# A change to a kernel

A Trainium2 kernel in Tile for eight cores. Each change is traced through the code before it is run; then its result is given, and at the end why.

## The inputs

From the reference program:

~~~python
kernel_name = 'mk_decoder_postln_d1_seqx_r4_24ba00'
~~~

The reference program's inputs, by name, type and shape, before any split over the cores:

~~~text
x: bfloat16 [8, 256, 256]
ctx_1024: bfloat16 [8, 256, 256]
L0_attn_W_kv: bfloat16 [256, 64]
L0_attn_g_kv: bfloat16 [64]
L0_attn_W_kdec: bfloat16 [64, 256]
L0_attn_W_vdec: bfloat16 [64, 256]
L0_attn_W_q: bfloat16 [256, 128]
L0_attn_W_qdec: bfloat16 [128, 256]
L0_attn_W_krope: bfloat16 [256, 512]
L0_attn_W_qrope: bfloat16 [128, 512]
L0_attn_W_o: bfloat16 [256, 256]
L0_xattn_W: bfloat16 [256, 256]
L0_xattn_b: bfloat16 [256]
L0_ffn_Wg: bfloat16 [256, 8]
L0_ffn_bg: bfloat16 [8]
L0_ffn_W1: bfloat16 [8, 256, 1024]
L0_ffn_b1: bfloat16 [8, 1024]
L0_ffn_W2: bfloat16 [8, 1024, 256]
L0_ffn_b2: bfloat16 [8, 256]
~~~

## The kernel

This version passes the check below.

~~~python
import numpy as np
import ml_dtypes
import concourse.bass as bass
import concourse.tile as tile
from concourse import mybir
from concourse.libnrt import PhysicalAddress, get_dma_mask_from_physical, logical_to_physical_core_id
BF = mybir.dt.bfloat16
F32 = mybir.dt.float32
F16 = mybir.dt.float16
I32 = mybir.dt.int32
U32 = mybir.dt.uint32
AF = mybir.ActivationFunctionType
OP = mybir.AluOpType
AX = mybir.AxisListType
ET = mybir.EngineType
CORES = ("core_a", "core_b", "hbm")
def input_shard_spec():
    return {"x": (CORES, None, None), "ctx_1024": (CORES, None, None)}
def _tables():
    inv = 1.0 / 10000.0 ** (np.arange(0, 32, 2, dtype=np.float32) / 32)
    fr = np.outer(np.arange(256, dtype=np.float32), inv)
    cos = np.cos(np.concatenate([fr, fr], -1)).T
    sin = np.sin(np.concatenate([fr, fr], -1)).T.copy()
    sin[:16] *= -1
    cos, sin = np.tile(cos, (4, 1)), np.tile(sin, (4, 1))
    rope = np.concatenate([cos, sin], 1).reshape(128, 2, 2, 128).transpose(0, 2, 1, 3).reshape(128, 512)
    return [rope.astype(ml_dtypes.bfloat16)]
def kernel(tc, ins, outs):
    nc = tc.nc
    PE, ACT, DVE, POOL, SP = nc.tensor, nc.scalar, nc.vector, nc.gpsimd, nc.sync
    ctx_ = []
    def open_(g):
        p = g.__enter__()
        ctx_.append(g)
        return p
    sb = open_(tc.sbuf_pool(name="sb", bufs=1))
    wk = open_(tc.sbuf_pool(name="wk", bufs=3))
    pb = open_(tc.psum_pool(name="pb", bufs=2))
    po = open_(tc.psum_pool(name="po", bufs=3))
    pj = open_(tc.psum_pool(name="pj", bufs=1))
    def big(dt=F32):
        return pb.tile([128, 2, 512] if dt == F32 else [128, 2, 1024], dt, tag="big", name="big")
    def small(dt=F32):
        return po.tile([128, 512] if dt == F32 else [128, 1024], dt, tag="small", name="small")
    (c_rope,) = [nc.inline_tensor(m, name="ctab%d" % i) for i, m in enumerate(_tables())]
    def load(eng, name, shape, src):
        t = sb.tile(shape, BF, name=name)
        eng.dma_start(out=t[:], in_=src)
        return t
    def kp(w):
        return ins[w].rearrange("(k p) n -> p k n", p=128)
    sched = tc.manual_schedule()
    sched.__enter__()
    ACT.preload_act_table_set("natural_log_exp_and_others")
    wz = sb.tile([128, 512], BF, name="wz")
    DVE.memset(wz[:], 0.0)
    onest = sb.tile([128, 128], BF, name="onest")
    DVE.memset(onest[:], 1.0)
    identt = sb.tile([128, 128], BF, name="identt")
    maskt = sb.tile([128, 128], BF, name="maskt")
    lowert = sb.tile([128, 128], BF, name="lowert")
    ident, lower, ones = identt[:], lowert[:], onest[:]
    POOL.affine_select(ident, ones, [[-1, 128]], OP.is_equal, 0.0, base=0, channel_multiplier=1)
    POOL.affine_select(maskt[:], wz[:, 0:128], [[1, 128]], OP.is_ge, -1e30, base=0, channel_multiplier=-1)
    x_sb = load(SP, "x_sb", [128, 2, 256], ins["x"][0].rearrange("(t p) d -> p t d", p=128))
    wkv = sb.tile([128, 2, 128], BF, name="wkv")
    DVE.memset(wkv[:], 0.0)
    SP.dma_start(out=wkv[:, :, 0:64], in_=kp("L0_attn_W_kv"))
    wq = load(SP, "wq", [128, 2, 128], kp("L0_attn_W_q"))
    wqr = load(SP, "wqr", [128, 1, 512], kp("L0_attn_W_qrope"))
    wkr = load(SP, "wkr", [128, 2, 512], kp("L0_attn_W_krope"))
    w1r = load(SP, "w1r", [8, 1024], ins["L0_ffn_W1"][:, 0, :])
    wqd = load(POOL, "wqd", [128, 256], ins["L0_attn_W_qdec"][:, :])
    wkd = load(POOL, "wkd", [64, 256], ins["L0_attn_W_kdec"][:, :])
    gkv = sb.tile([128, 1], BF, name="gkv")
    DVE.memset(gkv[:], 0.0)
    POOL.dma_start(out=gkv[0:64, :], in_=ins["L0_attn_g_kv"].rearrange("(p o) -> p o", o=1))
    wqdP = sb.tile([128, 16, 32], BF, name="wqdP")
    wkdP = sb.tile([128, 16, 32], BF, name="wkdP")
    DVE.memset(wqdP[:], 0.0)
    DVE.memset(wkdP[:], 0.0)
    POOL.tensor_copy(wqdP[:, :, 0:16], wqd[:].rearrange("p (h i) -> p h i", i=16))
    POOL.tensor_copy(wkdP[0:64, :, 0:16], wkd[:].rearrange("p (h i) -> p h i", i=16))
    xb = load(POOL, "xb", [128, 256], ins["L0_xattn_b"][:].partition_broadcast(128))
    b2 = load(POOL, "b2", [8, 256], ins["L0_ffn_b2"][:, :])
    wg = load(POOL, "wg", [128, 2, 8], kp("L0_ffn_Wg"))
    bg = load(POOL, "bg", [1, 8], ins["L0_ffn_bg"].rearrange("(o n) -> o n", o=1))
    w1n = sb.tile([8, 1024], BF, name="w1n")
    w1d = nc.dram_tensor("w1d", [8, 1024], BF)
    rope = load(SP, "rope", [128, 2, 2, 128], c_rope.rearrange("p (t c n) -> p t c n", t=2, c=2))
    wvd = sb.tile([128, 256], BF, name="wvd")
    DVE.memset(wvd[:], 0.0)
    SP.dma_start(out=wvd[0:64, :], in_=ins["L0_attn_W_vdec"][:, :])
    c_sb = load(SP, "c_sb", [128, 2, 256], ins["ctx_1024"][0].rearrange("(t p) d -> p t d", p=128))
    wo = load(SP, "wo", [128, 2, 256], kp("L0_attn_W_o"))
    xw = load(SP, "xw", [128, 2, 256], kp("L0_xattn_W"))
    pm32 = sb.tile([128, 2], F32, name="pm32")
    DVE.tensor_reduce(pm32[:], ident.rearrange("p (a b j) -> p b a j", b=2, j=16), AX.XY, OP.add)
    epsk = sb.tile([128, 1], F32, name="epsk")
    DVE.memset(epsk[:], 1e-6)
    epsl = sb.tile([128, 1], F32, name="epsl")
    DVE.memset(epsl[:], 1e-5)
    vaug = sb.tile([128, 2, 16, 17], BF, name="vaug")
    DVE.memset(vaug[:, :, :, 16:17], 1.0)
    caug = sb.tile([128, 2, 16, 17], BF, name="caug")
    DVE.memset(caug[:, :, :, 16:17], 1.0)
    w1 = sb.tile([128, 8, 2, 1024], BF, name="w1")
    w2 = sb.tile([128, 8, 8, 256], BF, name="w2")
    def load_w1(e):
        if e < 8:
            SP.dma_start(out=w1[:, e], in_=ins["L0_ffn_W1"][e].rearrange("(k p) f -> p k f", p=128))
    def load_w2(e):
        if e < 8:
            SP.dma_start(out=w2[:, e], in_=ins["L0_ffn_W2"][e].rearrange("(j p) d -> p j d", p=128))
    load_w1(0)
    load_w1(1)
    def shift_w1(e):
        POOL.dma_start(out=w1[:, e], in_=w1d[e].partition_broadcast(128).unsqueeze(1).to_broadcast([128, 2, 1024]), accum_op=OP.add)
        SP.dma_start(out=w1[0:1, e, 0], in_=ins["L0_ffn_b1"][e].rearrange("(o n) -> o n", o=1))
        load_w1(e + 4)
        load_w2(e + 2)
    def transposed(dst_of, src, evac):
        ps = small(BF)
        for k in range(2):
            PE.transpose(ps[:, k * 128:k * 128 + 128], src[:, k * 128:k * 128 + 128], ident)
        evac(dst_of, ps[:, 0:256].rearrange("p (k n) -> p k n", k=2))
    def vcopy(d, s):
        DVE.tensor_copy(d, s)
    def acopy(d, s):
        ACT.copy(d, s)
    xT = sb.tile([128, 2, 256], BF, name="xT")
    junkp = pj.tile([128, 512], F32, name="junkp")
    def fill(n, w=512):
        for _ in range(n):
            PE.matmul(junkp[:, 0:w], wz[:, 0:128], wz[:, 0:w], start=True, stop=True)
    fill(5)
    transposed(xT[:, :, 0:128], x_sb[:, 0], acopy)
    transposed(xT[:, :, 128:256], x_sb[:, 1], vcopy)
    def rot(w, k, name):
        r = sb.tile([128, k, 512], BF, name=name)
        wv = w[:].rearrange("p k (h s i) -> p (k h) s i", s=2, i=16)
        rv = r[:].rearrange("p k (h s i) -> p (k h) s i", s=2, i=16)
        DVE.tensor_copy(rv[:, :, 0, :], wv[:, :, 1, :])
        DVE.tensor_copy(rv[:, :, 1, :], wv[:, :, 0, :])
        return r
    fill(1)
    pkt = big()
    pk = pkt[:, 0, 0:256]
    for k in range(2):
        PE.matmul(pk, wkv[:, k], xT[:, k], start=(k == 0), stop=(k == 1))
    pq = small()
    for k in range(2):
        PE.matmul(pq[:, 0:256], wq[:, k], xT[:, k], start=(k == 0), stop=(k == 1))
    sq = sb.tile([128, 256], BF, name="sq")
    ACT.activation(sq[:], pk, AF.Square)
    qcT = sb.tile([128, 256], BF, name="qcT")
    wqrR = rot(wqr, 1, "wqrR")
    DVE.tensor_copy(qcT[:], pq[:, 0:256])
    wkrR = rot(wkr, 2, "wkrR")
    pm = big()
    PE.matmul(pm[:, 0, 0:256], ones, sq[:], start=True, stop=True)
    fill(1)
    lnr = sb.tile([128, 256], F32, name="lnr")
    ACT.activation(lnr[:], pm[:, 0, 0:256], AF.Ln, bias=epsk[:], scale=1.0 / 64)
    rinv = sb.tile([128, 256], F32, name="rinv")
    ACT.activation(rinv[:], lnr[:], AF.Exp, scale=-0.5)
    kvT = sb.tile([128, 256], BF, name="kvT")
    SC1 = float(1.0 / np.sqrt(48.0))
    qkR = [sb.tile([128, 4, 2, 128], BF, name="qkR%d" % t) for t in range(2)]
    qkC = [sb.tile([128, 4, 2, 128], BF, name="qkC%d" % t) for t in range(2)]
    def unit_mm(t, g):
        ts = slice(t * 128, t * 128 + 128)
        gs = slice(g * 128, g * 128 + 128)
        ps = small()
        for i in range(2):
            for k in range(2):
                PE.matmul(ps[:, i * 256 + 128:i * 256 + 256], (wkrR if i else wkr)[:, k, gs], xT[:, k, ts],
                          start=(k == 0), stop=(k == 1))
        for i in range(2):
            PE.matmul(ps[:, i * 256:i * 256 + 128], (wqrR if i else wqr)[:, 0, gs], qcT[:, ts], start=True, stop=True)
        return ps
    def unit_raw(ps):
        raw = wk.tile([128, 512], BF, name="roperaw")
        ACT.copy(raw[:], ps[:])
        return raw
    def unit_rope(t, g, raw, via_act):
        if via_act:
            raw = unit_raw(raw)
        tmp = wk.tile([128, 512], BF, name="ropetmp")
        DVE.tensor_tensor(tmp[:].rearrange("p (c a n) -> p c a n", c=2, a=2), raw[:].rearrange("p (c a n) -> p c a n", c=2, a=2),
                          rope[:, t].unsqueeze(2).to_broadcast([128, 2, 2, 128]), OP.mult)
        return lambda: DVE.tensor_tensor(qkR[t][:, g].rearrange("p a n -> p (a n)"), tmp[:, 0:256], tmp[:, 256:512], OP.add)
    def unit(t, g, via_act):
        return unit_rope(t, g, unit_mm(t, g), via_act)
    def content(t, gp):
        ts = slice(t * 128, t * 128 + 128)
        pc = small()
        for gi in range(2):
            g = 2 * gp + gi
            o = pc[:, gi * 256:gi * 256 + 256]
            PE.matmul(o[:, 0:128], wqdP[:, 4 * g:4 * g + 4, :].rearrange("p h i -> p (h i)"), qcT[:, ts], start=True, stop=True)
            PE.matmul(o[:, 128:256], wkdP[:, 4 * g:4 * g + 4, :].rearrange("p h i -> p (h i)"), kvT[:, ts], start=True, stop=True)
        ACT.copy(qkC[t][:, 2 * gp:2 * gp + 2].rearrange("p b c n -> p (b c n)"), pc[:])
    def values(t):
        pv = small()
        PE.matmul(pv[:, 0:256], kvT[:, t * 128:t * 128 + 128], wvd[:], start=True, stop=True)
        ACT.copy(vaug[:, t, :, 0:16], pv[:, 0:256].rearrange("p (h i) -> p h i", i=16))
    def self_scores(t, todo):
        w = 128 * (t + 1) * len(todo[0][1])
        tiles = [big() for _ in todo]
        for ps, (rp, gps) in zip(tiles, todo):
            nm = 128 * len(gps)
            for ri in range(2):
                PE.matmul(ps[:, ri, 0:nm], ident, maskt[:].unsqueeze(1).to_broadcast([128, len(gps), 128]), start=True, stop=False)
        gps = todo[0][1]
        for kb in range(t, -1, -1):
            for gi, g in enumerate(gps):
                c0 = (gi + len(gps) * (kb != t)) * 128
                for src, first in ((qkC, True), (qkR, False)):
                    for ps, (rp, _) in zip(tiles, todo):
                        for ri in range(2):
                            r = 32 * (2 * rp + ri)
                            PE.matmul(ps[:, ri, c0:c0 + 128], src[kb][r:r + 32, g, 1, :], src[t][r:r + 32, g, 0, :],
                                      start=first and kb != t, stop=not first and (kb != t or gi == len(gps) - 1))
        res = []
        for ps, (rp, gps) in zip(tiles, todo):
            P = wk.tile([128, 2, w], BF, name="P%d" % t, bufs=4)
            ACT.activation(P[:], ps[:, :, 0:w], AF.Exp, scale=SC1)
            res.append((rp, gps, P))
        return res
    def self_av(t, o, rp, gps, P):
        nb = t + 1
        for ri in range(2):
            for gi, g in enumerate(gps):
                h = 4 * g + 2 * rp + ri
                for kb in range(nb):
                    c0 = (gi + len(gps) * (kb != t)) * 128
                    PE.matmul(o[:, h * 17:h * 17 + 17], P[:, ri, c0:c0 + 128], vaug[:, kb, h, :], start=(kb == 0), stop=(kb == nb - 1))
    rec = sb.tile([128, 4, 16], F32, name="rec")
    x1b = sb.tile([128, 2, 256], BF, name="x1b")
    x1T = sb.tile([128, 2, 256], BF, name="x1T")
    x2b = sb.tile([128, 2, 256], BF, name="x2b")
    x2T = sb.tile([128, 2, 256], BF, name="x2T")
    def ln_stats(z):
        st = wk.tile([128, 6], F32, name="st")
        DVE.bn_stats(st[:], z)
        mv = wk.tile([128, 2], F32, name="mv")
        DVE.bn_aggr(mv[:], st[:])
        return mv
    def ln_rstd(mv):
        rs = wk.tile([128, 1], F32, name="rs")
        ACT.activation(rs[:], mv[:, 1:2], AF.Ln, bias=epsl[:], scale=1.0)
        rs2 = wk.tile([128, 1], F32, name="rs2")
        ACT.activation(rs2[:], rs[:], AF.Exp, scale=-0.5)
        return rs2
    def ln_apply(out, z, mv, rs2):
        DVE.tensor_scalar(out, z, mv[:, 0:1], rs2[:], OP.subtract, OP.mult)
    def post(t, which, o):
        w, res, dst, dstT = ((wo, x_sb, x1b, x1T), (xwT, x1b, x2b, x2T))[which]
        ov = o[:, 0:272].rearrange("p (h i) -> p h i", i=17)
        rc = rec[:, 2 * which + t, :]
        DVE.reciprocal(rc.unsqueeze(2), ov[:, :, 16:17])
        att = wk.tile([128, 256], BF, name="att")
        DVE.tensor_tensor(att[:].rearrange("p (h i) -> p h i", i=16), ov[:, :, 0:16],
                          rc.unsqueeze(2).to_broadcast([128, 16, 16]), OP.mult)
        yield
        attT = wk.tile([128, 2, 128], BF, name="attT")
        transposed(attT[:], att[:], vcopy)
        yield
        pz = small()
        PE.matmul(pz[:, 0:256], ident, res[:, t], start=True, stop=False)
        if which:
            PE.matmul(pz[:, 0:256], ident, xb[:], start=False, stop=False)
        for k in range(2):
            PE.matmul(pz[:, 0:256], attT[:, k], w[:, k], start=False, stop=(k == 1))
        mv = ln_stats(pz[:, 0:256])
        yield
        rs2 = ln_rstd(mv)
        ln_apply(dst[:, t], pz[:, 0:256], mv, rs2)
        yield
        transposed(dstT[:, :, t * 128:t * 128 + 128], dst[:, t], vcopy)
        yield
    def x_scores(t, g, rp):
        ps = big()
        for par in range(2):
            for kb in range(2):
                c0 = (par * 2 + kb) * 128
                for ri in range(2):
                    r = 32 * (2 * rp + ri)
                    PE.matmul(ps[:, ri, c0:c0 + 128], ctxM[par][r:r + 32, g, kb * 128:kb * 128 + 128],
                              x1T[r:r + 32, g, t * 128:t * 128 + 128], start=True, stop=True)
        P = wk.tile([128, 2, 512], BF, name="Px", bufs=4)
        ACT.activation(P[:], ps[:], AF.Exp, scale=0.25)
        return P
    def x_av(t, o, g, rp, P):
        for ri in range(2):
            for par in range(2):
                h = 8 * g + 2 * (2 * rp + ri) + par
                for kb in range(2):
                    c0 = (par * 2 + kb) * 128
                    PE.matmul(o[:, h * 17:h * 17 + 17], P[:, ri, c0:c0 + 128], caug[:, kb, h, :], start=(kb == 0), stop=(kb == 1))
    ctxM = [sb.tile([128, 2, 256], BF, name="ctxM%d" % i) for i in range(2)]
    xwT = sb.tile([128, 2, 256], BF, name="xwT")
    b2T = sb.tile([128, 2, 8], F32, name="b2T")
    ctxT = sb.tile([128, 2, 256], BF, name="ctxT")
    every = [sb.tile([128, 8, 256], BF, name="every%d" % t) for t in range(2)]
    def prep_ctx():
        for t in range(2):
            transposed(ctxT[:, :, t * 128:t * 128 + 128], c_sb[:, t], vcopy)
        for i in range(2):
            POOL.tensor_scalar(ctxM[i][:], ctxT[:], pm32[:, i:i + 1], None, OP.mult)
    def prep_misc():
        for t in range(2):
            transposed(xwT[:, :, t * 128:t * 128 + 128], xw[:, t], vcopy)
        pbt = small(BF)
        for k in range(2):
            PE.transpose(pbt[:, k * 8:k * 8 + 8], b2[:, k * 128:k * 128 + 128], ident[0:8, 0:8])
        DVE.tensor_copy(b2T[:], pbt[:, 0:16].rearrange("p (k e) -> p k e", k=2))
    iota5 = sb.tile([128, 512], F16, name="iota5")
    iota8 = sb.tile([128, 8], F32, name="iota8")
    mx = sb.tile([128, 2, 8], F32, name="mx")
    ix = sb.tile([128, 2, 8], U32, name="ix")
    oh = sb.tile([128, 2, 2, 2, 8], BF, name="oh")
    ohs = sb.tile([128, 2, 2, 8], BF, name="ohs")
    eg0 = sb.tile([128, 8], BF, name="eg0")
    dl = sb.tile([128, 2], F32, name="dl")
    wts = sb.tile([128, 2, 2], F32, name="wts")
    ee = sb.tile([128, 2], F32, name="ee")
    e1 = sb.tile([128, 2], F32, name="e1")
    junk = sb.tile([128, 2], F32, name="junk")
    def route(t):
        pg = small()
        for k in range(2):
            PE.matmul(pg[:, 0:8], x2T[:, k, t * 128:t * 128 + 128], wg[:, k], start=(k == 0), stop=False)
        PE.matmul(pg[:, 0:8], ones[0:1, :], bg[:], start=False, stop=True)
        DVE.max(mx[:, t], pg[:, 0:8])
        DVE.max_index(ix[:, t], mx[:, t], pg[:, 0:8])
        if t:
            DVE.tensor_tensor(dl[:], mx[:, :, 1], mx[:, :, 0], OP.subtract)
            ACT.activation(ee[:], dl[:], AF.Exp)
            ACT.activation(junk[:], ee[:], AF.Gelu)
        ixb = ix[:, t, 0:2].unsqueeze(2).to_broadcast([128, 2, 8])
        i8b = iota8[:].unsqueeze(1).to_broadcast([128, 2, 8])
        DVE.tensor_tensor(oh[:, t, 0], i8b, ixb, OP.is_equal)
        DVE.tensor_tensor(oh[:, t, 1], i8b, ixb, OP.is_gt)
    def route_sums(t):
        DVE.tensor_tensor(ohs[:, t], oh[:, t, :, 0], oh[:, t, :, 1], OP.add)
        if t == 0:
            DVE.tensor_tensor(eg0[:], ohs[:, 0, 0], ohs[:, 0, 1], OP.add)
    okc = sb.tile([128, 64], F32, name="okc")
    okd = sb.tile([128, 64], F32, name="okd")
    okb = sb.tile([128, 64], BF, name="okb")
    oki = sb.tile([1, 1], I32, name="oki")
    def softmax_check():
        rf = rec[:].rearrange("p a h -> p (a h)")
        POOL.tensor_scalar(okc[:], rf, 1e-30, None, OP.is_ge)
        POOL.tensor_scalar(okd[:], rf, 1e30, None, OP.is_le)
        POOL.tensor_tensor(okb[:], okc[:], okd[:], OP.mult)
    def softmax_flag():
        pf = small()
        PE.matmul(pf[:, 0:64], ones, okb[:], start=True, stop=True)
        DVE.tensor_reduce(oki[:], pf[0:1, 0:64], AX.X, OP.min)
    def load_flag():
        return nc.values_load(oki[0:1, 0:1], min_val=0, max_val=128,
                              skip_runtime_bounds_check_because="count of rows in range")
    def safe_attention():
        qk = sb.tile([128, 2, 2, 4, 2, 128], BF, name="sfqk")
        for t in range(2):
            DVE.tensor_copy(qk[:, 0, t], qkC[t][:])
            DVE.tensor_copy(qk[:, 1, t], qkR[t][:])
        mk = sb.tile([128, 3, 128], BF, name="sfmk")
        DVE.memset(mk[:, 0], 0.0)
        DVE.tensor_copy(mk[:, 1], maskt[:])
        DVE.memset(mk[:, 2], -1e30)
        def at(ap, i):
            return ap[:, bass.ds(i, 1)].rearrange("p a n -> p (a n)")
        mrow = sb.tile([128, 8], F32, name="sfmr")
        def head(which, t, h, o):
            n = 8 if which else 4
            scale = 0.25 if which else SC1
            g, mr = h // n, mrow[:, bass.ds(h % n, 1)]
            qm = wk.tile([128, 2, 128], BF, name="sfq", bufs=1)
            ps = big()
            if which:
                DVE.tensor_scalar(qm[:, 0], x1T[:, bass.ds(g, 1), bass.ds(t * 128, 128)].rearrange("p a n -> p (a n)"), mr, None, OP.mult)
                PE.matmul(ps[:, 0, 0:256], qm[:, 0], at(ctxT[:], g), start=True, stop=True)
            else:
                for c in range(2):
                    q = qk[:, c, bass.ds(t, 1), bass.ds(g, 1), 0, :].rearrange("p a b n -> p (a b n)")
                    DVE.tensor_scalar(qm[:, c], q, mr, None, OP.mult)
                for kb in range(2):
                    d = ps[:, 0, kb * 128:kb * 128 + 128]
                    PE.matmul(d, at(mk[:], 1 - t + kb), ident, start=True, stop=False)
                    for c in range(2):
                        PE.matmul(d, qm[:, c], at(qk[:, c, kb, :, 1, :], g), start=False, stop=(c == 1))
            m = wk.tile([128, 1], F32, name="sfm", bufs=1)
            DVE.tensor_reduce(m[:], ps[:, 0, 0:256], AX.X, OP.max)
            DVE.tensor_scalar(m[:], m[:], -scale, None, OP.mult)
            P = wk.tile([128, 256], BF, name="sfP", bufs=1)
            ACT.activation(P[:], ps[:, 0, 0:256], AF.Exp, bias=m[:], scale=scale)
            pt = big(BF)
            for kb in range(2):
                PE.transpose(pt[:, 0, kb * 128:kb * 128 + 128], P[:, kb * 128:kb * 128 + 128], ident)
            PT = wk.tile([128, 2, 128], BF, name="sfPT", bufs=1)
            DVE.tensor_copy(PT[:], pt[:, 0, 0:256].rearrange("p (k n) -> p k n", n=128))
            for kb in range(2):
                PE.matmul(o[:, bass.ds(h * 17, 17)], PT[:, kb], at((caug if which else vaug)[:, kb], h), start=(kb == 0), stop=(kb == 1))
        for which in range(2):
            w, res, dst, dstT = ((wo, x_sb, x1b, x1T), (xwT, x1b, x2b, x2T))[which]
            n = 8 if which else 4
            DVE.tensor_reduce(mrow[:, 0:n], ident.rearrange("p (r j) -> p r j", r=n), AX.X, OP.add)
            with tc.For_i(0, 2) as t:
                o = small()
                with tc.For_i(0, 16) as h:
                    head(which, t, h, o)
                ov = o[:, 0:272].rearrange("p (h i) -> p h i", i=17)
                rc = wk.tile([128, 16], F32, name="sfrc", bufs=1)
                DVE.reciprocal(rc[:].unsqueeze(2), ov[:, :, 16:17])
                att = wk.tile([128, 256], BF, name="att")
                DVE.tensor_tensor(att[:].rearrange("p (h i) -> p h i", i=16), ov[:, :, 0:16],
                                  rc[:].unsqueeze(2).to_broadcast([128, 16, 16]), OP.mult)
                attT = wk.tile([128, 2, 128], BF, name="attT")
                transposed(attT[:], att[:], vcopy)
                pz = small()
                rt = wk.tile([128, 256], BF, name="sfr", bufs=1)
                DVE.tensor_copy(rt[:], at(res[:], t))
                PE.matmul(pz[:, 0:256], ident, rt[:], start=True, stop=False)
                if which:
                    PE.matmul(pz[:, 0:256], ident, xb[:], start=False, stop=False)
                for k in range(2):
                    PE.matmul(pz[:, 0:256], attT[:, k], w[:, k], start=False, stop=(k == 1))
                mv = ln_stats(pz[:, 0:256])
                z = wk.tile([128, 256], BF, name="sfz", bufs=1)
                ln_apply(z[:], pz[:, 0:256], mv, ln_rstd(mv))
                DVE.tensor_copy(at(dst[:], t), z[:])
                transposed(dstT[:, :, bass.ds(t * 128, 128)], z[:], vcopy)
    G01, G23 = (0, 1), (2, 3)
    jobs = [(g, rp) for g in range(2) for rp in range(2)]
    P0, P1, X0, X1 = [], [], [], []
    def s0(*todo):
        P0.extend(self_scores(0, todo))
    def s1(rp, gps):
        P1.extend(self_scores(1, [(rp, gps)]))
    def xs(t, i):
        (X0, X1)[t].append(jobs[i] + (x_scores(t, *jobs[i]),))
    DVE.tensor_scalar(w1n[:], w1r[:], -1.0, None, OP.mult)
    SP.dma_start(out=w1d[:, :], in_=w1n[:])
    load_w1(2)
    load_w1(3)
    load_w2(0)
    load_w2(1)
    DVE.scalar_tensor_tensor(kvT[:], pk, gkv[:, 0:1], rinv[:], OP.mult, OP.mult)
    POOL.affine_select(lower, ones, [[1, 128]], OP.is_gt, 0.0, base=0, channel_multiplier=-1)
    POOL.iota(iota5[:], [[1, 512]], base=0, channel_multiplier=0, allow_small_or_imprecise_dtypes=True)
    POOL.iota(iota8[:], [[1, 8]], base=0, channel_multiplier=0, allow_small_or_imprecise_dtypes=True)
    a0 = unit(0, 0, False)
    a1 = unit(0, 1, True)
    a0(), a1()
    content(0, 0)
    a0 = unit(0, 2, False)
    a1 = unit(0, 3, True)
    a0(), a1()
    s0((0, G01), (1, G01))
    a0 = unit(1, 0, False)
    psu = unit_mm(1, 1)
    content(0, 1)
    a1 = unit_rope(1, 1, psu, True)
    a0(), a1()
    content(1, 0)
    s0((0, G23), (1, G23))
    values(0)
    a0 = unit(1, 2, False)
    psu = unit_mm(1, 3)
    a0()
    raw = unit_raw(psu)
    s1(0, G01)
    POOL.tensor_copy(caug[:, :, :, 0:16], c_sb[:].rearrange("p t (h i) -> p t h i", i=16))
    for t in range(2):
        POOL.memset(every[t][:, 1:8], 0.0)
    shift_w1(0)
    shift_w1(1)
    prep_ctx()
    o0 = small()
    for a in P0:
        self_av(0, o0, *a)
    content(1, 1)
    p00 = post(0, 0, o0)
    next(p00)
    unit_rope(1, 3, raw, False)()
    s1(1, G01)
    next(p00)
    s1(0, G23)
    values(1)
    next(p00)
    o1 = small()
    self_av(1, o1, *P1[0])
    next(p00)
    s1(1, G23)
    self_av(1, o1, *P1[1])
    fill(2)
    next(p00)
    self_av(1, o1, *P1[2])
    self_av(1, o1, *P1[3])
    xs(0, 0)
    p01 = post(1, 0, o1)
    next(p01)
    xs(0, 1)
    fill(2)
    next(p01)
    prep_misc()
    for e in range(2, 6):
        shift_w1(e)
    xs(0, 2)
    next(p01)
    q0 = small()
    x_av(0, q0, *X0[0])
    next(p01)
    fill(1)
    xs(0, 3)
    x_av(0, q0, *X0[1])
    fill(2)
    next(p01)
    x_av(0, q0, *X0[2])
    xs(1, 0)
    x_av(0, q0, *X0[3])
    p10 = post(0, 1, q0)
    next(p10)
    xs(1, 1)
    fill(2)
    xs(1, 2)
    next(p10)
    q1 = small()
    x_av(1, q1, *X1[0])
    fill(1)
    xs(1, 3)
    x_av(1, q1, *X1[1])
    next(p10)
    fill(1)
    x_av(1, q1, *X1[2])
    fill(1)
    x_av(1, q1, *X1[3])
    p11 = post(1, 1, q1)
    next(p11)
    softmax_check()
    next(p10)
    fill(1)
    next(p11)
    next(p10)
    next(p11)
    softmax_flag()
    route(0)
    fill(2)
    next(p11)
    route_sums(0)
    fill(3)
    safe = load_flag()
    next(p11)
    with tc.If(safe < 128, preferred_fallthrough_block=True, name="safe"):
        safe_attention()
        route(0)
        route_sums(0)
    route(1)
    route_sums(1)
    fill(3)
    x2g = sb.tile([128, 2, 128], BF, name="x2g")
    POOL.memset(x2g[:, :, 0:1], 1.0)
    POOL.tensor_copy(x2g[:, :, 1:128], x2b[:, :, 1:128])
    pr = small()
    gt1 = ohs[:, 1, 1].unsqueeze(1).to_broadcast([128, 2, 8])
    PE.matmul(pr[:, 0:16], ones, ohs[:, 0].rearrange("p a e -> p (a e)"), start=True, stop=False)
    PE.matmul(pr[:, 0:16], ones, ohs[:, 1].rearrange("p a e -> p (a e)"), start=False, stop=True)
    pos = pr[:, 16:32].rearrange("p (t e) -> p t e", t=2)
    PE.matmul(pos, ones, gt1, start=True, stop=False)
    PE.matmul(pos[:, 0], lower, ohs[:, 0, 0], start=False, stop=False)
    PE.matmul(pos[:, 0], ones, ohs[:, 0, 1], start=False, stop=False)
    PE.matmul(pos[:, 1], lower, ohs[:, 1, 0], start=False, stop=False)
    PE.matmul(pos[:, 1], ones, eg0[:], start=False, stop=True)
    fill(3)
    DVE.tensor_scalar(e1[:], ee[:], 1.0, None, OP.add)
    DVE.reciprocal(wts[:, 0], e1[:])
    DVE.tensor_tensor(wts[:, 1], wts[:, 0], ee[:], OP.mult)
    cnti = sb.tile([1, 16], I32, name="cnti")
    psel = sb.tile([128, 2, 2, 8], F32, name="psel")
    DVE.tensor_tensor(psel[:], oh[:, :, 0], pos.unsqueeze(2).to_broadcast([128, 2, 2, 8]), OP.mult)
    pp = sb.tile([128, 2, 2], F32, name="pp")
    DVE.tensor_reduce(pp[:], psel[:], AX.X, OP.add)
    DVE.tensor_scalar(cnti[:, 0:8], pr[0:1, 0:8], 1.0, None, OP.max)
    DVE.tensor_copy(cnti[:, 8:16], pr[0:1, 8:16])
    engs = [ET.PE, ET.Activation]
    _, nreg = nc.values_load_multi_w_load_instructions(
        cnti[0:1, 0:8], engines=engs, min_val=1, max_val=256,
        skip_runtime_bounds_check_because="counts of tokens per expert")
    xgs = [sb.tile([128, 768], BF, name="xgs%d" % k) for k in range(2)]
    for k in range(2):
        POOL.memset(xgs[k][:, 512:768], 0.0)
    m2 = [junkp]
    sel = []
    for t in range(2):
        for r in range(2):
            a = wk.tile([128, 512], BF, name="a0", bufs=4)
            DVE.tensor_scalar(a[:], iota5[:], pp[:, t, r:r + 1], None, OP.is_equal)
            sel.append(a)
    _, oreg = nc.values_load_multi_w_load_instructions(
        cnti[0:1, 8:16], engines=[ET.DVE, ET.Activation], min_val=0, max_val=512,
        skip_runtime_bounds_check_because="prefix sums of counts")
    pxb = big()
    for h in range(2):
        px = [pxb[:, k, 0:256] if h == 0 else small()[:, 0:256] for k in range(2)]
        for i in range(4):
            for k in range(2):
                PE.matmul(px[k], x2b[:, i // 2, 128:256] if k else x2g[:, i // 2], sel[i][:, h * 256:h * 256 + 256], start=(i == 0), stop=(i == 3))
        hs = slice(h * 256, h * 256 + 256)
        DVE.tensor_copy(xgs[0][:, hs], px[0])
        ACT.copy(xgs[1][:, hs], px[1])
    yTs = [sb.tile([128, 768], BF, name="yT%d" % k) for k in range(2)]
    hT = [sb.tile([128, 8, 256], BF, name="hT%d" % i) for i in range(2)]
    m2.append(small())
    PE.matmul(m2[1][:], wz[:, 0:128], wz[:], start=True, stop=True)
    xes = [xgs]
    for e in range(1, 8):
        xe = [sb.tile([128, 256], BF, name="xe%d_%d" % (e, k)) for k in range(2)]
        for k in range(2):
            DVE.tensor_copy(xe[k][:], xgs[k][:, bass.ds(oreg[e], 256)])
        xes.append(xe)
    def mm1(e):
        n = nreg[e]
        s0 = PE.shape_register(e)
        PE.move_shape([s0], [[(1, n)]])
        sa = ACT.shape_register(e)
        ACT.move_shape([sa], [[(1, n), (256, 4)]])
        for jh in range(2):
            ps = big()
            pv = ps[:].rearrange("p b (j n) -> p (b j) n", n=256)
            for jj in range(4):
                j = jh * 4 + jj
                for k in range(2):
                    PE.matmul(pv[:, jj, :].shape_from_register(s0), w1[:, e, k, j * 128:j * 128 + 128],
                              xes[e][k][:, 0:256].shape_from_register(s0), start=(k == 0), stop=(k == 1))
            ACT.activation(hT[e % 2][:, jh * 4:jh * 4 + 4, :].shape_from_register(sa),
                           pv.shape_from_register(sa), AF.Gelu)
    def mm2(e, act):
        s0 = PE.shape_register(e)
        ps = m2[e % 2]
        for dt in range(2):
            for j in range(8):
                PE.matmul(ps[:, dt * 256:dt * 256 + 256].shape_from_register(s0), w2[:, e, j, dt * 128:dt * 128 + 128],
                          hT[e % 2][:, j, :].shape_from_register(s0), start=(j == 0), stop=(j == 7))
        for dt in range(2):
            dst, src = yTs[dt][:, bass.ds(oreg[e], 256)], ps[:, dt * 256:dt * 256 + 256]
            if act and dt:
                ACT.activation(dst, src, AF.Identity, bias=b2T[:, dt, e:e + 1])
            else:
                DVE.tensor_scalar(dst, src, b2T[:, dt, e:e + 1], None, OP.add)
    def combine_matrix(t):
        t0 = wk.tile([128, 512], BF, name="t0")
        t1 = wk.tile([128, 512], BF, name="t1")
        eng = (POOL, DVE)[t]
        eng.tensor_scalar(t0[:], iota5[:], pp[:, t, 0:1], wts[:, 0, t:t + 1], OP.is_equal, OP.mult)
        eng.tensor_scalar(t1[:], iota5[:], pp[:, t, 1:2], wts[:, 1, t:t + 1], OP.is_equal, OP.mult)
        eng.tensor_tensor(T[:, t], t0[:], t1[:], OP.add)
    TT = sb.tile([128, 4, 256], BF, name="TT")
    for e in range(6, 8):
        shift_w1(e)
    T = sb.tile([128, 2, 512], BF, name="T")
    combine_matrix(0)
    mm1(0)
    for e in range(1, 8):
        mm1(e)
        mm2(e - 1, False)
        if e == 2:
            combine_matrix(1)
        if e == 7:
            ACT.preload_act_table_set("natural_log_exp_and_others")
        if e == 6:
            pt = small(BF)
            for s in range(4):
                for t in range(2):
                    PE.transpose(pt[:, s * 256 + t * 128:s * 256 + t * 128 + 128], T[:, t, s * 128:s * 128 + 128], ident)
            DVE.tensor_copy(TT[:], pt[:].rearrange("p (s n) -> p s n", s=4))
    mm2(7, True)
    m2.append(small())
    for _ in range(2):
        PE.matmul(m2[2][:], wz[:, 0:128], wz[:], start=True, stop=True)
    ys = sb.tile([128, 4, 256], BF, name="ys")
    py = small(BF)
    for s in range(4):
        for dt in range(2):
            PE.transpose(py[:, s * 256 + dt * 128:s * 256 + dt * 128 + 128], yTs[dt][:, s * 128:s * 128 + 128], ident)
    pzs = [small() for _ in range(2)]
    for t in range(2):
        PE.matmul(pzs[t][:, 0:256], ident, x2b[:, t], start=True, stop=False)
    DVE.tensor_copy(ys[:, 0:2], py[:, 0:512].rearrange("p (s n) -> p s n", s=2))
    ACT.copy(ys[:, 2:4], py[:, 512:1024].rearrange("p (s n) -> p s n", s=2))
    for t in range(2):
        for s in range(4):
            PE.matmul(pzs[t][:, 0:256], TT[:, s, t * 128:t * 128 + 128], ys[:, s], start=False, stop=(s == 3))
    mine = [e[:, 0] for e in every]
    mv = [None, None]
    mv[0] = ln_stats(pzs[0][:, 0:256])
    rs0 = ln_rstd(mv[0])
    mv[1] = ln_stats(pzs[1][:, 0:256])
    ln_apply(mine[0], pzs[0][:, 0:256], mv[0], rs0)
    ln_apply(mine[1], pzs[1][:, 0:256], mv[1], ln_rstd(mv[1]))
    sched.__exit__(None, None, None)
    out_t = outs[0].rearrange("b (t p) d -> t p b d", p=128)
    with tc.collective(replica_groups=[list(range(8))], shared_outs=[e[:, 1:8] for e in every], sems=8) as cc:
        recv = cc.sems
        for arm in tc.SwitchCoreId([ET.Pool, ET.SP, ET.Activation]):
            rank = arm.logical % 8
            node = arm.node_id_4
            phys = [logical_to_physical_core_id(arm.logical - rank + r, node) for r in range(8)]
            masks = [get_dma_mask_from_physical(p, phys[0]) for p in phys]
            root = PhysicalAddress.from_phys(phys[0], node_id=node)
            if rank:
                for t in range(2):
                    cc.remote_dma(every[t][:, rank], mine[t], remote_sem=recv[4 * t + rank // 2], pid=root.pnc,
                                  routing_id=root.rid, dma_engine_mask=masks[rank])
                continue
            cc.wait_entry_barrier(synchronizes=[e[:, 1:8] for e in every])
            for t in range(2):
                for p in range(4):
                    lo, hi = 2 * p, 2 * p + 2
                    cc.wait_inc(recv[4 * t + p], sum(bin(m).count("1") for m in masks[max(lo, 1):hi]),
                                acquire=[every[t][:, max(lo, 1):hi]])
                    (SP, ACT)[p // 2].dma_start(out=out_t[t][:, lo:hi], in_=every[t][:, lo:hi])
    for g in reversed(ctx_):
        g.__exit__(None, None, None)
~~~

## The check

Each version is built for the chip and then run in the instruction-level simulator with its race detector on. The run must end, and the outputs must be finite and agree with the reference within bounds. A version can fail by a data race, a semaphore race, a deadlock, NaN or inf, wrong values, a read of memory that it has not written, or a refusal by the build. The simulator fills memory that was never written with NaN and refuses most reads of bytes that still belong to an earlier tile. Tile gives a tile its slot at its first write; tiles of one tag take their slots in the order in which the code first writes them, while other ready work may be reordered; a deadlock over slots is found when the kernel is built.

## Change 1, to the kernel above

~~~diff
--- before.py
+++ after.py
@@ -638,62 +638,62 @@
                               xes[e][k][:, 0:256].shape_from_register(s0), start=(k == 0), stop=(k == 1))
             ACT.activation(hT[e % 2][:, jh * 4:jh * 4 + 4, :].shape_from_register(sa),
                            pv.shape_from_register(sa), AF.Gelu)
-    def mm2(e, act):
+    def mm2(e, last):
         s0 = PE.shape_register(e)
-        ps = m2[e % 2]
+        ps = big()[:, :, 0:256] if last else m2[e % 2][:].rearrange("p (b n) -> p b n", b=2)
+        if last:
+            for dt in range(2):
+                PE.matmul(ps[:, dt], wz[:, 0:128], wz[:, 0:256], start=True, stop=True)
         for dt in range(2):
             for j in range(8):
-                PE.matmul(ps[:, dt * 256:dt * 256 + 256].shape_from_register(s0), w2[:, e, j, dt * 128:dt * 128 + 128],
+                PE.matmul(ps[:, dt, :].shape_from_register(s0), w2[:, e, j, dt * 128:dt * 128 + 128],
                           hT[e % 2][:, j, :].shape_from_register(s0), start=(j == 0), stop=(j == 7))
         for dt in range(2):
-            dst, src = yTs[dt][:, bass.ds(oreg[e], 256)], ps[:, dt * 256:dt * 256 + 256]
-            if act and dt:
+            dst, src = yTs[dt][:, bass.ds(oreg[e], 256)], ps[:, dt, :]
+            if last and dt:
                 ACT.activation(dst, src, AF.Identity, bias=b2T[:, dt, e:e + 1])
             else:
                 DVE.tensor_scalar(dst, src, b2T[:, dt, e:e + 1], None, OP.add)
     def combine_matrix(t):
         t0 = wk.tile([128, 512], BF, name="t0")
         t1 = wk.tile([128, 512], BF, name="t1")
-        eng = (POOL, DVE)[t]
-        eng.tensor_scalar(t0[:], iota5[:], pp[:, t, 0:1], wts[:, 0, t:t + 1], OP.is_equal, OP.mult)
-        eng.tensor_scalar(t1[:], iota5[:], pp[:, t, 1:2], wts[:, 1, t:t + 1], OP.is_equal, OP.mult)
-        eng.tensor_tensor(T[:, t], t0[:], t1[:], OP.add)
+        POOL.tensor_scalar(t0[:], iota5[:], pp[:, t, 0:1], wts[:, 0, t:t + 1], OP.is_equal, OP.mult)
+        POOL.tensor_scalar(t1[:], iota5[:], pp[:, t, 1:2], wts[:, 1, t:t + 1], OP.is_equal, OP.mult)
+        POOL.tensor_tensor(T[:, t], t0[:], t1[:], OP.add)
     TT = sb.tile([128, 4, 256], BF, name="TT")
     for e in range(6, 8):
         shift_w1(e)
     T = sb.tile([128, 2, 512], BF, name="T")
-    combine_matrix(0)
+    for t in range(2):
+        combine_matrix(t)
     mm1(0)
     for e in range(1, 8):
         mm1(e)
-        mm2(e - 1, False)
-        if e == 2:
-            combine_matrix(1)
         if e == 7:
             ACT.preload_act_table_set("natural_log_exp_and_others")
-        if e == 6:
-            pt = small(BF)
-            for s in range(4):
-                for t in range(2):
-                    PE.transpose(pt[:, s * 256 + t * 128:s * 256 + t * 128 + 128], T[:, t, s * 128:s * 128 + 128], ident)
-            DVE.tensor_copy(TT[:], pt[:].rearrange("p (s n) -> p s n", s=4))
+        mm2(e - 1, False)
+    pt = small(BF)
+    for s in range(4):
+        for t in range(2):
+            PE.transpose(pt[:, s * 256 + t * 128:s * 256 + t * 128 + 128], T[:, t, s * 128:s * 128 + 128], ident)
     mm2(7, True)
-    m2.append(small())
+    DVE.tensor_copy(TT[:], pt[:].rearrange("p (s n) -> p s n", s=4))
     for _ in range(2):
-        PE.matmul(m2[2][:], wz[:, 0:128], wz[:], start=True, stop=True)
+        PE.matmul(m2[1][:], wz[:, 0:128], wz[:], start=True, stop=True)
     ys = sb.tile([128, 4, 256], BF, name="ys")
-    py = small(BF)
+    py = big(BF)
     for s in range(4):
         for dt in range(2):
-            PE.transpose(py[:, s * 256 + dt * 128:s * 256 + dt * 128 + 128], yTs[dt][:, s * 128:s * 128 + 128], ident)
+            PE.transpose(py[:, s // 2, s % 2 * 256 + dt * 128:s % 2 * 256 + dt * 128 + 128], yTs[dt][:, s * 128:s * 128 + 128], ident)
     pzs = [small() for _ in range(2)]
     for t in range(2):
         PE.matmul(pzs[t][:, 0:256], ident, x2b[:, t], start=True, stop=False)
-    DVE.tensor_copy(ys[:, 0:2], py[:, 0:512].rearrange("p (s n) -> p s n", s=2))
-    ACT.copy(ys[:, 2:4], py[:, 512:1024].rearrange("p (s n) -> p s n", s=2))
-    for t in range(2):
-        for s in range(4):
-            PE.matmul(pzs[t][:, 0:256], TT[:, s, t * 128:t * 128 + 128], ys[:, s], start=False, stop=(s == 3))
+    DVE.tensor_copy(ys[:, 0:2], py[:, 0, 0:512].rearrange("p (s n) -> p s n", s=2))
+    ACT.copy(ys[:, 2:4], py[:, 1, 0:512].rearrange("p (s n) -> p s n", s=2))
+    for s0 in range(0, 4, 2):
+        for t in range(2):
+            for s in (s0, s0 + 1):
+                PE.matmul(pzs[t][:, 0:256], TT[:, s, t * 128:t * 128 + 128], ys[:, s], start=False, stop=(s == 3))
     mine = [e[:, 0] for e in every]
     mv = [None, None]
     mv[0] = ln_stats(pzs[0][:, 0:256])
~~~

### Trace

1. The diff in order.
 - `mm2(e, last)`: for `last` the output is `big()[:, :, 0:256]` (tag "big", two banks), otherwise a `[128, 2, 256]` view of `m2[e % 2]`. Two zero matmuls are added for `last`, and the index `ps[:, dt, :]` replaces a column slice.
 - `combine_matrix`: both `t` run on POOL, ahead of `mm1(0)`. Tags `t0`, `t1`, tile `T`.
 - Loop: the table preload moves ahead of `mm2(6)`, and the `pt` block moves after the loop.
 - `TT` copy: moved after `mm2(7, True)`. `m2[2]` is gone, and the two filler matmuls write `m2[1]`.
 - `py`: a `big(BF)` tile instead of a small one, with new indices.
 - Final accumulation: order is now pair of s, then t, then s.

2. Shapes in `mm2`. For e = 0, `m2[0]` is `junkp`, `[128, 512]`. `rearrange("p (b n) -> p b n", b=2)` gives steps 256 and 1, so `ps[:, 1, :]` is columns 256 to 511, exactly the old `dt * 256` slice. `shape_from_register(s0)` receives a partition dim and one 256-long free dim, the form that `pv[:, jj, :]` has in `mm1`, matching the register's `[(1, n)]`. For e = 7 the view has free step 512 between `dt` values, so `ps[:, 0]` lies in the tile's first 2 KiB bank and `ps[:, 1]` in its second. Each matmul output stays within one bank.

3. Does expert 7 read PSUM columns never written under this tile? The matmuls write only n columns, while the evacuation reads 256. The lines `PE.matmul(ps[:, dt], wz[:, 0:128], wz[:, 0:256], start=True, stop=True)` write all 256 columns in both banks with zeros first. The j = 0 matmul with `start=True` then clears bits and overwrites n columns; the Trainium skill's PSUM page says only the bits are cleared, so columns n to 255 keep zero. For e = 0..6, `junkp` was fully written by `fill`, whose width is 512, and `m2[1]` by the 512-wide `wz` matmul before `mm1(0)`. Every evacuated column has a writer.

4. Tail values in `yTs`. Expert e writes 256 columns at `oreg[e]`, and expert e+1 overwrites from its own start. With counts summing to 512, expert 7 ends its real columns at 512 when non-empty; an empty one writes from 512 on. Columns 0 to 511 thus end with real data, and the order of dynamic-offset writes is tracked on the `yTs` tiles. The final evacuation has DVE writing `yTs[0]` and ACT writing `yTs[1]`, and `oreg` was loaded for both DVE and Activation. Unchanged meaning.

5. Tag "big", two slots of two banks. `mm1(6)` uses both slots, `mm1(7)` jh = 0 takes slot 0 and jh = 1 slot 1. `mm2(7)` takes slot 0 at its zero matmul, after the Gelu of jh = 0 has read it. `py` takes slot 1 after the Gelu of jh = 1. Could PE wait on something behind it? Both Gelus depend only on matmuls of `mm1(7)`, earlier on PE; the ACT work ahead of them is earlier Gelus. The matmuls of `mm2(7)` need those Gelus through `hT[1]` anyway. No cycle.

6. Tag "small", three slots. First writes run `pr`, the two h = 1 `px` tiles, `m2[1]`, `pt`, `pzs[0]`, `pzs[1]`. With slots A, B, C: `pr` A, `px` B and C, `m2[1]` A after the DVE reads of `pr`, `pt` B, `pzs[0]` C. Does `pzs[1]` find a slot? The last use of `m2[1]` is now the pair of fillers, which PE issues before the `py` transposes and before `pzs`; its last reader is the DVE evacuation of expert 5. A therefore frees, and B frees after the `TT` copy. That copy sits on DVE behind the evacuation of `yTs[0]`, which needs only `mm2(7)`'s matmuls, all ahead of `pzs`. Neither choice of slot makes a loop. Removing `m2[2]` and the small `py` leaves demand lower than before. No line reads `m2[2]` any more.

7. The fillers write `m2[1]` while an earlier reader may be active? The reader is the DVE `tensor_scalar` of `mm2(5)`; the write is on the same tile, so a tracked dependency orders it. Nothing reads `m2[1]` afterwards.

8. `py` indices. `s // 2, s % 2 * 256 + dt * 128` groups as (s % 2) * 256. s = 0, dt = 0: bank 0, 0 to 127. s = 1, dt = 1: bank 0, 384 to 511. s = 2, dt = 0: bank 1, 0 to 127. s = 3, dt = 1: bank 1, 384 to 511. `big(BF)` is `[128, 2, 1024]` of 2 bytes, 2048 bytes per half, one bank each. `py[:, 0, 0:512]` goes to `ys[:, 0:2]` and `py[:, 1, 0:512]` to `ys[:, 2:4]`, the right s pairs. Transpose output is BF, like its `yTs` input. DVE and ACT read different banks, so the collision described on the PSUM page cannot arise; the `mm2(7)` evacuations on DVE and ACT likewise read separate banks.

9. `combine_matrix(1)` on POOL. Operands `iota5`, `pp`, `wts`, `t0`, `t1`, `T` are all SBUF, and the two-op form with pointer scalars is the one used for t = 0, with only the t index changed. Tags `t0` and `t1` have three buffers and two tiles each. `pp` and `wts` are written by DVE before the expert loop. `T` is complete before `pt` is transposed, since PE waits on POOL. POOL ahead of it holds only `shift_w1(6)` and `(7)`, whose inputs are loads from SP and `w1d`; neither waits on PE work after `pt`.

10. `TT`'s writer is the copy after `mm2(7, True)`; its first reader is the final accumulation, later in the code. `pt` transposes cover s 0..3 and t 0..1, 1024 columns of BF, one bank.

11. Final accumulation. `pzs[0]` and `pzs[1]` are separate tiles in separate banks, so the Trainium skill's warning about two open groups in one bank does not apply. Order: t0 s0, s1; t1 s0, s1; t0 s2, s3; t1 s2, s3. Each begins from the `start=True` residual matmul and stops at s = 3. The sum is the same.

12. Names. `for s0 in range(0, 4, 2)` rebinds the enclosing function `s0`, whose last call is in the self-attention part; `mm1` and `mm2` use their own local `s0`. The loop variable harms nothing. The preload at e = 7 still follows the last Gelu on ACT, as `mm2(6, False)` issues nothing there.

13. Weighing. No step left a fault standing. The riskiest new access is the 256-column read of the fresh "big" tile in `mm2(7)`, closed by the two zero `wz` matmuls; next is the slot of `pzs[1]`, closed by the fillers being the last use of `m2[1]`. The forecast is that the version passes.

Verdict before the run: it passes the check (chance of passing: 90 in 100).

### Result

The version passed the check.

## Why change 1 passed

A near version read memory that it had not written, or went out of bounds:

~~~text
concourse.bass_interp.WorkerFailure: Worker process crashed during simulation: 1 (exit code 1), 2 (exit code 1), 3 (exit code 1), 4 (exit code 1), 5 (exit code 1), 6 (exit code 1), 7 (exit code 1), 8 (exit code 1)
Worker 1 raised RuntimeError: Attempt to read data for psum tensor big_1621 (id: 96) accessed memory that's potentially conflicting with
- big_803 (line 42, id: 52)
(The other workers' errors are in this exception's `raised`, and on stderr.)
~~~

From that version to this one:

~~~diff
--- before.py
+++ after.py
@@ -642,4 +642,7 @@
         s0 = PE.shape_register(e)
         ps = big()[:, :, 0:256] if last else m2[e % 2][:].rearrange("p (b n) -> p b n", b=2)
+        if last:
+            for dt in range(2):
+                PE.matmul(ps[:, dt], wz[:, 0:128], wz[:, 0:256], start=True, stop=True)
         for dt in range(2):
             for j in range(8):
~~~

Expert 7 is where this could most easily have broken. For `last`, `ps` is a fresh `big()` tile, and its accumulation writes only n columns per `dt` through `shape_from_register(s0)`. The evacuation reads all 256, through `src = ps[:, dt, :]`. The line `PE.matmul(ps[:, dt], wz[:, 0:128], wz[:, 0:256], start=True, stop=True)`, run for both `dt`, writes those columns first. The next `start=True` clears bits, not data (the Trainium skill's PSUM page), so columns n to 255 keep zeros.

The near version lacks exactly those three lines. Its message refuses a read of `big_1621` over bytes conflicting with `big_803`. The three lines write only the tile of `mm2(7)`, and that tile is read only by its evacuation, so the refused read is this evacuation; `big_803` is an earlier holder of bytes that the n-column writes did not replace. The message itself names neither instruction. The deciding rule, from the check and the message, is that most reads, this evacuation's among them, may not touch bytes still belonging to an earlier tile.

In the earlier passing kernel `m2[1]` was filled by a 512-wide `wz` matmul, so the same evacuation was covered.

From the code, for counts summing to 512 the stale tail would land in `yTs` columns from 512 on, which the transposes of columns 0 to 511 never read. The near version on a chip: not run.

The other moves hold: `pzs[1]` can take the slot of `m2[1]`, whose last use is the fillers, or that of `pt` after the `TT` copy.

The trace in hindsight. The forecast was right. Step 3 decided it: it set the n written columns against the 256 read and closed the gap with the two `wz` matmuls, which is what the near version's failure confirms.

Step 9 is false where it says "POOL ahead of it holds only `shift_w1(6)` and `(7)`": `combine_matrix(0)`, the `x2g` memset and copy, and the two `xgs` memsets also precede `combine_matrix(1)` there. None waits on PE work after `pt`, so its conclusion stands. Step 5 is too strong where it says that both Gelus "depend only on matmuls of `mm1(7)`": they write `hT[1]`, so they also wait for the matmuls of `mm2(5)` that read it. Those are earlier on PE too, so there is still no cycle.

The pass settles the slot doubts of steps 5 and 6 for the build. No step rested on left-out lines.

To carry over. When an accumulator with a register-set width moves from a long-lived, fully written tile to a fresh slot, compare the columns the evacuation reads with those written under the new tile, and find the line that fills the remainder.
